# A change to a kernel

A Trainium2 kernel in raw Bass. Each change is traced through the code before it is run; then its result is given, and at the end why.

## The inputs

From the reference program:

~~~python
kernel_name = 'mk_prb_d1_jaxref_r8_01c802'
~~~

The reference program's inputs, by name, type and shape:

~~~text
L0_attn_x: float32 [32, 256, 128]
L0_attn_wq: float32 [128, 1024]
L0_attn_wk: float32 [128, 256]
L0_attn_wv: float32 [128, 256]
L0_attn_wr: float32 [128, 64]
L0_attn_wo: float32 [1024, 128]
L0_ffn_Win: float32 [128, 64]
L0_ffn_bin_: float32 [64]
L0_ffn_W1: float32 [64, 16]
L0_ffn_b1: float32 [64, 16]
L0_ffn_W2: float32 [64, 16]
L0_ffn_b2: float32 [64]
L0_ffn_Wout: float32 [64, 128]
L0_ffn_bout: float32 [128]
~~~

## The kernel

This version passes the check below. Parts that the changes do not touch are left out, as marked.

~~~python
import concourse.bass as bass
from concourse import mybir
from contextlib import ExitStack
import numpy as np
B, N, E = 32, 256, 128
NH, NKV, D, ND = 16, 4, 64, 4
HP = NH // 2
NB = N // 128
F = D // 2
GH = 128 // F
NG = NH // GH
M, INNER = 64, 16
SCALE = float(D) ** -0.5
BIG = 1.0e9
EPS = 1.0e-5
ROUND = 12582912.0
TURN = 6.283185
RING = 4
MIX = 2
TURN_STEP = 7
TRIG_STEP = 12
PARTS = 3
HC = INNER // 2
C_ID, C_BEFORE, C_FREQ, C_COLS = 0, 128, 256, 256 + 2 * NG * 128
def shape_constants():
    c = np.zeros((128, C_COLS), np.float32)
    row, col = np.arange(128)[:, None], np.arange(128)[None, :]
    c[:, C_ID:C_ID + 128] = row == col
    c[:, C_BEFORE:C_BEFORE + 128] = row < col
# ... lines 30 to 39 left out
def routed_attention_block(nc, x, wq, wk, wv, wr, wo, Win, bin_, W1, b1, W2, b2, Wout, bout, consts, out):
    fp32, bf16 = mybir.dt.float32, mybir.dt.bfloat16
    ALU, ACT, AX = mybir.AluOpType, mybir.ActivationFunctionType, mybir.AxisListType
    ctx = ExitStack()
    with ctx:
        def sb(name, shape, dt=fp32):
            return ctx.enter_context(nc.sbuf_tensor(name, shape, dt))
        def sem(name):
            return ctx.enter_context(nc.semaphore(name))
        cst = sb("cst", [128, C_FREQ])
        ident = cst[:, C_ID:C_ID + 128]
        ident_bf = sb("ident_bf", [128, 128], bf16)
        before_bf = sb("before_bf", [128, 128], bf16)
        ones_bf = sb("ones_bf", [128, 128], bf16)
        freq_bf = sb("freq_bf", [PARTS * 2 * NH, 2, NG * 128], bf16)
        quarter = sb("quarter", [128, 1])
        eps = sb("eps", [128, 1])
        ones_row = sb("ones_row", [1, 128])
        wq_sb = sb("wq_sb", [128, NH * D])
        wq_rot = sb("wq_rot", [128, NH * D])
        wk_two = sb("wk_two", [128, NKV, 2, D])
        wk_rot = sb("wk_rot", [128, NKV, 2, D])
        wv_sb = sb("wv_sb", [128, NKV * D])
        wr_sb = sb("wr_sb", [128, NH * ND])
        wo_sb = sb("wo_sb", [128, HP, E])
        win_two = sb("win_two", [128, 2, M])
        wout_two = sb("wout_two", [128, E])
        w2_out = sb("w2_out", [128, HC, E])
        bin_sb = sb("bin_sb", [128, 1])
        b2_sb = sb("b2_sb", [128, 1])
        w1_in = sb("w1_in", [128, INNER])
        b1_in = sb("b1_in", [128, INNER])
        w2_in = sb("w2_in", [128, INNER])
        w1_sb = sb("w1_sb", [128, HC])
        b1_sb = sb("b1_sb", [128, HC])
        w2_sb = sb("w2_sb", [128, HC])
        bout_in = sb("bout_in", [1, E])
# ... lines 77 to 82 left out
        xn = sb("xn", [128, NB, E])
        xnT = sb("xnT", [128, 2, N])
        lg = sb("lg", [128, NB * NH, ND])
        ge0 = sb("ge0", [128, NB * NH, 3])
# ... lines 87 to 90 left out
        mem_bf = sb("mem_bf", [128, NB * NH, ND], bf16)
        low = sb("low", [128, NB * NH, 1])
        slot = sb("slot", [128, 2, NB * NH, ND])
        sel = sb("sel", [128, NB * NH, 2, ND])
        sv = sb("sv", [128, NB * NH, 2])
        se = sb("se", [128, NB * NH, 2])
        smax = sb("smax", [128, NB * NH, 1])
        ssum = sb("ssum", [128, NB * NH, 1])
        wslot = sb("wslot", [128, 2, NB, NH, 2])
        pos_bf = sb("pos_bf", [128, NB, 2, NH], bf16)
        posT = sb("posT", [PARTS * 2 * NH, N], bf16)
        code = sb("code", [64, 2, 2, 2 * N])
        whole = sb("whole", [128, 2 * N])
        cs = sb("cs", [128, 2, NG, 2, 2 * N])
        pair_cs = sb("pair_cs", [128, 2, 2, 2 * N])
        prod_q = sb("prod_q", [128, 2, 2, 2 * N])
        prod_k = sb("prod_k", [128, 2, 2 * N])
        rot = sb("rot", [128, 2, 2, 2 * N])
        qk = sb("qk", [128, 4, 2, 2, 2 * N])
        k_sb = sb("k_sb", [128, 2, 2, N])
        later = sb("later", [128, 2, 768])
        merged = sb("merged", [128, 2, 768])
        neg_max = sb("neg_max", [128, RING, 4])
        total = sb("total", [128, RING, 4])
        exp0 = sb("exp0", [128, 2, 384])
        recip0 = sb("recip0", [128, 2, 2])
        coef1 = sb("coef1", [128, 2, 2])
        scaled = sb("scaled", [128, 2, 384])
        probs = sb("probs", [128, 2, 384])
        probsT = sb("probsT", [128, 4, 384])
        v_sb = sb("v_sb", [128, 2, NB, NKV * D])
        yT = sb("yT", [128, 2, HP, N])
        sT = sb("sT", [128, 2, N])
        hT = sb("hT", [128, HC, N])
        freq_in = pair_cs[0:PARTS * 2 * NH, :, :, :].rearrange("p r c i -> p (r c i)")[:, 0:2 * NG * 128]
        wk_in = prod_q[:, 0, 0, 0:NKV * D]
        st = merged[:, 0, 0:B * NB * 6].rearrange("p (t c) -> p t c", c=6)
        def pb(name):
            return ctx.enter_context(nc.psum_tensor(name, [128, 512], fp32))
        p_near, p_far0, p_far1 = pb("p_near"), pb("p_far0"), pb("p_far1")
        p_exp, p_qk, p_misc, p_pt, p_y = (pb(n) for n in ("p_exp", "p_qk", "p_misc", "p_pt", "p_y"))
        consts_in, weights_in = sem("consts_in"), sem("weights_in")
        x_all_in, norm_step, std_ready = sem("x_all_in"), sem("norm_step"), sem("std_ready")
        norm_sync, weights_made, consts_made = sem("norm_sync"), sem("weights_made"), sem("consts_made")
        zeroed, stats_read = sem("zeroed"), sem("stats_read")
        ffn_step, bias_mm, bias_made = sem("ffn_step"), sem("bias_mm"), sem("bias_made")
        x_ln_in = [sem("x_ln_in0"), sem("x_ln_in1")]
        x_out_in = [sem("x_out_in0"), sem("x_out_in1")]
        stored = [sem("stored0"), sem("stored1")]
        xn_made, xnT_mm, xnT_made = sem("xn_made"), sem("xnT_mm"), sem("xnT_made")
        logits_mm, logits_made, sT_made = sem("logits_mm"), sem("logits_made"), sem("sT_made")
        route_step, mem_made, slot_made, slot_exp = sem("route_step"), sem("mem_made"), sem("slot_made"), sem("slot_exp")
        diff_made, wslot_made = sem("diff_made"), sem("wslot_made")
        pos_mm, pos_sel, pos_made = sem("pos_mm"), sem("pos_sel"), sem("pos_made")
        code_mm, code_made = sem("code_mm"), sem("code_made")
        posT_mm, posT_made = sem("posT_mm"), sem("posT_made")
        v_mm, v_made = sem("v_mm"), sem("v_made")
        turn_mm, whole_made, frac_made, abs_made = sem("turn_mm"), sem("whole_made"), sem("frac_made"), sem("abs_made")
        first_table_made, table_made = sem("first_table_made"), sem("table_made")
        q_mm, k_mm, q_prod, k_prod, k_kept = sem("q_mm"), sem("k_mm"), sem("q_prod"), sem("k_prod"), sem("k_kept")
        rot_made = sem("rot_made")
        qk_in = [sem(f"qk_in{r}") for r in range(4)]
        pair_cs_in = [sem("pair_cs_in0"), sem("pair_cs_in1")]
        near_mm, far0_mm, far1_mm = sem("near_mm"), sem("far0_mm"), sem("far1_mm")
        near_kept, far_kept = sem("near_kept"), sem("far_kept")
        near_merged, far_merged, max_made = sem("near_merged"), sem("far_merged"), sem("max_made")
        near_masked, far_masked = sem("near_masked"), sem("far_masked")
        exp0_made, exp1_made = sem("exp0_made"), sem("exp1_made")
        recip0_made, coef1_step, scaled_made = sem("recip0_made"), sem("coef1_step"), sem("scaled_made")
        probs_made, pt_mm, pt_made = sem("probs_made"), sem("pt_mm"), sem("pt_made")
        y_mm, yT_made = sem("y_mm"), sem("yT_made")
        relu_made = sem("relu_made")
        pe_waited, dve_waited, pool_waited = sem("pe_waited"), sem("dve_waited"), sem("pool_waited")
        out_mm, out_read = sem("out_mm"), sem("out_read")
        WEIGHT_LOADS = 7 + 6 * 2
        x_tok = x.rearrange("b (n p) e -> p b n e", p=128)
        out_tok = out.rearrange("b (n p) e -> p b n e", p=128)
        def wait(eng, s, value):
            if not (isinstance(value, int) and value <= 0):
                eng.wait_ge(s, value)
        def first(b):
            return isinstance(b, int) and b == 0
        def loads_of(b, par):
            return b * 8 + (16 - 8 * par)
        def body(eng, steps, prologue):
            prologue()
            steps(0, 0, True)
            with eng.Fori(0, (B - 2) // 2) as i:
                steps(i * 2 + 1, 1, True)
                steps(i * 2 + 2, 0, True)
            steps(B - 1, 1, False)
        def lagged(b, k, lag):
            g = k - lag
            if g < 0:
                return b - 1, g + NH, not first(b)
            return b, g, g < NH
        def placed(b, hp):
            return qk_in[hp % 4], 64 * (b * 2 + hp // 4 + 1)
        ROTATE = {**{k: ((k // 2 + 2,), ()) if k % 2 == 0 else ((), (k // 2 + 2,)) for k in range(12)},
                  13: ((HP,), (HP,)), 14: ((HP + 1,), ()), 15: ((), (HP + 1,))}
        def rotated(b, k, more):
            hp = {NH - 4: None, NH - 3: HP}.get(k, k // 2 + 2 if k % 2 == 0 else None)
            if hp is None or (hp >= HP and not more):
                return ()
            return ((b, hp),) if hp < HP else ((b + 1, hp - HP),)
        block = ctx.enter_context(nc.Block())
        @block.sync
        def _(sp):
            def load_ln(nb, par):
                wait(sp, xn_made, nb - 1)
                sp.dma_start(x_ln[:, par], x_tok[:, bass.ds(nb, 1)]).then_inc(x_ln_in[par], 16)
            def place(b, hp, par):
                H, r = b * HP + hp, hp % 4
                wait(sp, near_mm, 2 * H - 6)
                if hp == 0:
                    sp.wait_ge(code_made, 2 * b + 2)
                for h in range(2):
                    head = 2 * hp + h
                    c0 = 64 - 64 * h
                    sp.dma_start(qk[c0:c0 + ND, r, :, h, :], code[ND * head:ND * head + ND, par]).then_inc(qk_in[r], 16)
                wait(sp, rot_made, 2 * H + 2)
                for h in range(2):
                    sp.dma_start(qk[64 * h:64 * h + 64, r, :, h, :], rot[64 * h:64 * h + 64, hp % 2]).then_inc(qk_in[r], 16)
            def replicate(b, hp, par):
                H, r = b * HP + hp, hp % 2
                wait(sp, q_prod, H - 1)
                wait(sp, k_prod, H - 1)
                if hp == 0:
                    sp.wait_ge(first_table_made, 2 * b + 2)
                if hp == GH // 2:
                    sp.wait_ge(table_made, 2 * b + 2)
                for h in range(2):
                    rows = cs[64 * (hp % 2) + F * h:64 * (hp % 2) + F * h + F, par, hp // 2]
                    for half in range(2):
                        to = 64 * h + F * half
                        sp.dma_start(pair_cs[to:to + F, r], rows).then_inc(pair_cs_in[r], 16)
            def prologue():
                sp.dma_start(cst[:, :], consts[:, 0:C_FREQ]).then_inc(consts_in, 16)
                sp.dma_start(freq_in, consts[0:PARTS * 2 * NH, C_FREQ:C_COLS]).then_inc(consts_in, 16)
# ... lines 230 to 232 left out
                sp.dma_start(wq_sb[:, :], wq).then_inc(weights_in, 16)
                sp.dma_start(wk_in, wk).then_inc(weights_in, 16)
                sp.dma_start(wv_sb[:, :], wv).then_inc(weights_in, 16)
                sp.dma_start(wr_sb[:, :], wr).then_inc(weights_in, 16)
                sp.dma_start(wo_sb[:, :, :], wo.rearrange("(h p) e -> p h e", p=128)).then_inc(weights_in, 16)
                sp.dma_start(bout_in[:, :], bout.rearrange("(o e) -> o e", o=1)).then_inc(weights_in, 16)
                col = lambda v: v.rearrange("(m o) -> m o", o=1)
                sp.dma_start(b2_sb[0:64, :], col(b2)).then_inc(weights_in, 16)
                for half in range(2):
                    rows = slice(64 * half, 64 * half + 64)
                    sp.dma_start(win_two[:, half, :], Win).then_inc(weights_in, 16)
                    for dst, src in ((w1_in, W1), (b1_in, b1), (w2_in, W2), (wout_two, Wout)):
                        sp.dma_start(dst[rows, :], src).then_inc(weights_in, 16)
                    sp.dma_start(bin_sb[rows, :], col(bin_)).then_inc(weights_in, 16)
                load_ln(0, 0)
                sp.dma_start(x_out[:, 0], x_tok[:, 0:1]).then_inc(x_out_in[0], 16)
                sp.wait_ge(zeroed, 1)
                replicate(0, 0, 0)
                replicate(0, 1, 0)
                place(0, 0, 0)
                replicate(0, 2, 0)
                place(0, 1, 0)
            def steps(b, par, more):
                for k in range(NH):
                    if k == 0 and more:
                        load_ln(b + 1, 1 - par)
                    if k == NH - 1:
                        if not first(b):
                            sp.wait_ge(out_read, b)
                            sp.dma_start(out_tok[:, bass.ds(b - 1, 1)], x_out[:, 1 - par]).then_inc(stored[1 - par], 16)
                        if more:
                            if not first(b):
                                sp.wait_ge(stored[1 - par], loads_of(b - 1, 1 - par))
                            sp.dma_start(x_out[:, 1 - par], x_tok[:, bass.ds(b + 1, 1)]).then_inc(x_out_in[1 - par], 16)
                    if k % 2 == 1:
                        ahead = (k + 5) // 2
                        if ahead < HP:
                            replicate(b, ahead, par)
                        elif more and ahead > HP:
                            replicate(b + 1, ahead - HP, 1 - par)
                        now = (k + 3) // 2
                        if now < HP:
                            place(b, now, par)
                        elif more:
                            place(b + 1, now - HP, 1 - par)
                    if k == NH - 4 and more:
                        replicate(b + 1, 0, 1 - par)
            body(sp, steps, prologue)
            sp.wait_ge(out_read, B)
            sp.dma_start(out_tok[:, B - 1:B], x_out[:, (B - 1) % 2]).then_inc(stored[(B - 1) % 2], 16)
# ... lines 283 to 285 left out
        def _(pe):
            mm = nc.tensor.matmul
            def transpose_x(nb, par):
                pe.wait_ge(xn_made, nb + 1)
                wait(pe, out_read, nb - 2)
                if isinstance(nb, int) and nb == 1:
                    pe.wait_ge(v_made, 1)
                for blk in range(NB):
                    last = nc.tensor.transpose(p_misc[:, 128 * blk:128 * blk + 128], xn[:, blk, :], ident)
                last.then_inc(xnT_mm, 1)
            def logits(nb, par):
                pe.wait_ge(xnT_made, nb + 1)
                for blk in range(NB):
                    mm(p_misc[:, 64 * blk:64 * blk + 64], xnT[:, par, 128 * blk:128 * blk + 128], wr_sb[:, :],
                       start=True, stop=True)
                mm(p_misc[:, 128:384], win_two[:, :, :].rearrange("p a m -> p (a m)"), xnT[:, par],
                   start=True, stop=True).then_inc(logits_mm, 1)
            def values(nb, par):
                pe.wait_ge(frac_made, NG * (nb + 1))
                for blk in range(NB):
                    last = mm(p_misc[:, 256 * blk:256 * blk + 256], xnT[:, par, 128 * blk:128 * blk + 128],
                              wv_sb[:, :], start=True, stop=True)
                last.then_inc(v_mm, 1)
            def positions(nb, par):
                pe.wait_ge(mem_made, nb + 1)
                pe.wait_ge(logits_made, nb + 1)
                pe.wait_ge(sT_made, nb + 1)
                m = mem_bf[:, :, :].rearrange("p (n h) d -> p n (h d)", n=NB)
                mm(p_misc[:, 0:64], before_bf[:, :], m[:, 0], start=True, stop=True)
                mm(p_misc[:, 64:128], ones_bf[:, :], m[:, 0], start=True, stop=False)
                mm(p_misc[:, 64:128], before_bf[:, :], m[:, 1], start=False, stop=True).then_inc(pos_mm, 1)
            def codes(nb, par):
                pe.wait_ge(slot_made, nb + 1)
                pe.wait_ge(pos_sel, nb + 1)
                pe.sem_inc(pe_waited, 1)
                for s in range(2):
                    for blk in range(NB):
                        at = 256 * s + 128 * blk
                        last = nc.tensor.transpose(p_misc[0:64, at:at + 128], slot[:, s, NH * blk:NH * blk + NH, :].rearrange("p h d -> p (h d)"), ident)
                last.then_inc(code_mm, 1)
            def transpose_positions(nb):
                pe.wait_ge(pos_made, nb + 1)
                pe.wait_ge(code_made, 2 * nb + 2)
                for part in range(PARTS):
                    for blk in range(NB):
                        last = mm(p_misc[2 * NH * part:2 * NH * part + 2 * NH, 128 * blk:128 * blk + 128],
                                  pos_bf[:, blk].rearrange("p s h -> p (s h)"), ident_bf[:, :], start=True, stop=True)
                last.then_inc(posT_mm, 1)
            def turn(nb, t):
                if t == 0:
                    pe.wait_ge(posT_made, nb + 1)
                wait(pe, frac_made, NG * nb + t)
                for s in range(2):
                    last = mm(p_misc[:, 256 * s:256 * s + 256], freq_bf[:, s, 128 * t:128 * t + 128], posT[:, :], start=True, stop=True)
                last.then_inc(turn_mm, 1)
            def project_q(b, hp, par):
                H = b * HP + hp
                pe.wait_ge(xnT_made, b + 1)
                if hp % 2 == 0:
                    pe.wait_ge(k_kept, b * NKV + hp // 2 + 1)
                else:
                    pe.wait_ge(q_prod, H)
                mm(p_qk[:, 0:256], wq_sb[:, 128 * hp:128 * hp + 128], xnT[:, par], start=True, stop=True)
                mm(p_qk[:, 256:512], wq_rot[:, 128 * hp:128 * hp + 128], xnT[:, par], start=True, stop=True).then_inc(q_mm, 1)
            def project_k(b, kv, par):
                pe.wait_ge(xnT_made, b + 1)
                wait(pe, q_prod, b * HP + 2 * kv)
                mm(p_qk[:, 0:256], wk_two[:, kv].rearrange("p a d -> p (a d)"), xnT[:, par], start=True, stop=True)
                mm(p_qk[:, 256:512], wk_rot[:, kv].rearrange("p a d -> p (a d)"), xnT[:, par],
                   start=True, stop=True).then_inc(k_mm, 1)
            def scores(b, g):
                G, h, r = b * NH + g, g % 2, (g // 2) % 4
                if h == 0:
                    landed, value = placed(b, g // 2)
                    pe.wait_ge(landed, value)
                q, key = qk[:, r, 0, h, :], qk[:, r, 1, h, :].rearrange("p (t j) -> p t j", t=2)
                for bank, slot_t, free, done in ((p_far1, 1, far_kept, far1_mm), (p_far0, 0, far_merged, far0_mm)):
                    wait(pe, free, G)
                    for s in range(2):
                        last = mm(bank[:, 256 * s:256 * s + 256], q[:, 256 * s + 128:256 * s + 256], key[:, slot_t, :],
                                  start=True, stop=True)
                    last.then_inc(done, 1)
                wait(pe, near_merged, G)
                near = p_near[:, :].rearrange("p (t s j) -> p t s j", t=2, s=2)
                for s in range(2):
                    last = mm(near[:, :, s], q[:, 256 * s:256 * s + 128], key[:, :, 0:128], start=True, stop=True)
                last.then_inc(near_mm, 1)
            def transpose_probs(b, g):
                G = b * NH + g
                pe.wait_ge(probs_made, G + 1)
                wait(pe, pt_made, G)
                for j in range(3):
                    last = nc.tensor.transpose(p_pt[:, 128 * j:128 * j + 128], probs[:, g % 2, 128 * j:128 * j + 128], ident)
                last.then_inc(pt_mm, 1)
            def mix_values(b, hp, par):
                H, vs = b * HP + hp, slice(D * (hp // 2), D * (hp // 2) + D)
                pe.wait_ge(pt_made, 2 * H + 2)
                pe.wait_ge(v_made, b + 1)
                wait(pe, yT_made, H)
                for blk, at, cols in ((0, slice(0, 256), slice(0, 256)), (1, slice(128, 256), slice(256, 384))):
                    for h in range(2):
                        last = mm(p_y[64 * h:64 * h + 64, at], v_sb[:, par, blk, vs], probsT[:, (2 * hp + h) % 4, cols],
                                  start=(blk == 0), stop=(blk == 1))
                last.then_inc(y_mm, 1)
            def project_out(b, par, blk):
                pe.wait_ge(yT_made, HP * b + HP)
                pe.wait_ge(relu_made, HC * b + HC)
                o = p_misc[:, 128 * blk:128 * blk + 128]
                tok = slice(128 * blk, 128 * blk + 128)
                mm(o, ones_row[:, :], bias_row[:, :], start=True, stop=False)
                for c in range(HC):
                    mm(o, hT[:, c, tok], w2_out[:, c, :], start=False, stop=False)
                for hp in range(HP):
                    last = mm(o, yT[:, par, hp, tok], wo_sb[:, hp, :], start=False, stop=(hp == HP - 1))
                last.then_inc(out_mm, 1)
            def prologue():
                pe.wait_ge(consts_in, 32)
                pe.wait_ge(consts_made, 4)
                pe.wait_ge(weights_in, 16 * WEIGHT_LOADS)
                pe.wait_ge(weights_made, 6)
                mm(p_y[0:1, 0:128], b2_sb[0:64, :], wout_two[0:64, :], start=True, stop=True).then_inc(bias_mm, 1)
                transpose_x(0, 0)
                logits(0, 0)
                positions(0, 0)
                codes(0, 0)
                transpose_positions(0)
                for t in range(NG):
                    turn(0, t)
                values(0, 0)
                project_k(0, 0, 0)
                project_q(0, 0, 0)
                project_q(0, 1, 0)
                project_k(0, 1, 0)
                project_q(0, 2, 0)
                pe.wait_ge(bias_made, 1)
            def steps(b, par, more):
                for k in range(NH + (0 if more else MIX + 3)):
                    if k < NH and k % 4 == 3:
                        kv = (k + 5) // 4
                        if kv < NKV:
                            project_k(b, kv, par)
                        elif more:
                            project_k(b + 1, kv - NKV, 1 - par)
                    if k < NH:
                        scores(b, k)
# ... lines 431 to 436 left out
                    if k < NH and k % 2 == 1:
                        hp = (k + 5) // 2
                        if hp < HP:
                            project_q(b, hp, par)
                        elif more:
                            project_q(b + 1, hp - HP, 1 - par)
                    if more and k == 1:
# ... lines 444 to 469 left out
        def _(act):
            fn = nc.scalar.activation
            def keep_xT(nb, par):
                act.wait_ge(xnT_mm, nb + 1)
                wait(act, q_mm, HP * (nb - 1))
                fn(xnT[:, par], p_misc[:, 0:256], ACT.Copy).then_inc(xnT_made, 1)
            def keep_logits(nb, par):
                act.wait_ge(logits_mm, nb + 1)
                wait(act, wslot_made, nb)
                fn(lg[:, :, :].rearrange("p a d -> p (a d)"), p_misc[:, 0:128], ACT.Copy).then_inc(logits_made, 1)
                wait(act, relu_made, HC * (nb - 1))
                fn(sT[:, par], p_misc[:, 128:384], ACT.Identity, bias=bin_sb[:, 0:1]).then_inc(sT_made, 1)
            def keep_values(nb, par):
                act.wait_ge(v_mm, nb + 1)
                wait(act, y_mm, HP * (nb - 1))
                fn(v_sb[:, par].rearrange("p n d -> p (n d)"), p_misc[:, :], ACT.Copy).then_inc(v_made, 1)
            def slot_exps(nb):
                act.wait_ge(diff_made, nb + 1)
                wait(act, wslot_made, nb)
                fn(se[:, :, :], sv[:, :, :], ACT.Exp).then_inc(slot_exp, 1)
            def keep_codes(nb, par):
                act.wait_ge(code_mm, nb + 1)
                for r in range(4):
                    wait(act, qk_in[r], 128 * (nb - 1))
                fn(code[:, par, 0, :], p_misc[0:64, :], ACT.Copy, scale=-1.0, bias=1.0).then_inc(code_made, 1)
                fn(code[:, par, 1, :], p_misc[0:64, :], ACT.Copy, scale=-BIG).then_inc(code_made, 1)
            def keep_positions(nb):
                act.wait_ge(posT_mm, nb + 1)
                wait(act, turn_mm, NG * nb)
                fn(posT[:, :], p_misc[0:PARTS * 2 * NH, 0:256], ACT.Copy).then_inc(posT_made, 1)
            def keep_whole(nb, t):
                act.wait_ge(turn_mm, NG * nb + t + 1)
                wait(act, frac_made, NG * nb + t)
                fn(whole[:, :], p_misc[:, :], ACT.Copy, bias=ROUND).then_inc(whole_made, 1)
            def absolutes(nb, par, t):
                act.wait_ge(frac_made, NG * nb + t + 1)
                fn(cs[:, par, t, 0, :], cs[:, par, t, 1, :], ACT.Abs).then_inc(abs_made, 1)
            def trig(nb, par):
                act.wait_ge(abs_made, NG * (nb + 1))
                for groups, done in ((slice(0, 1), first_table_made), (slice(1, NG), table_made)):
                    cos, sin = cs[:, par, groups, 0, :], cs[:, par, groups, 1, :]
                    fn(cos, cos, ACT.Sin, bias=quarter[:, 0:1], scale=-TURN).then_inc(done, 1)
                    fn(sin, sin, ACT.Sin, scale=-TURN).then_inc(done, 1)
            def relu(b, par, c):
                if c == 0:
                    act.wait_ge(sT_made, b + 1)
                    wait(act, out_mm, NB * b)
                fn(hT[:, c], sT[:, par], ACT.Relu, bias=b1_sb[:, c:c + 1], scale=w1_sb[:, c:c + 1]).then_inc(relu_made, 1)
            def keep_far(b, g):
                G = b * NH + g
                act.wait_ge(far1_mm, G + 1)
                wait(act, far_merged, G - 1)
                fn(later[:, g % 2, 256:768], p_far1[:, :], ACT.Copy).then_inc(far_kept, 1)
            def keep_near(b, g):
                G = b * NH + g
                act.wait_ge(near_mm, G + 1)
                wait(act, near_merged, G - 1)
                fn(later[:, g % 2, 0:256], p_near[:, 256:512], ACT.Copy).then_inc(near_kept, 1)
            def exps(b, g, s):
                G, r = b * NH + g, g % RING
# ... lines 530 to 534 left out
                else:
                    wait(act, probs_made, G)
                    to = p_exp[:, 0:384]
                fn(to[:, 0:128], merged[:, g % 2, 128 * s:128 * s + 128], ACT.Exp,
                   bias=neg_max[:, r, s:s + 1], accum_out=total[:, r, s:s + 1])
                fn(to[:, 128:384], merged[:, g % 2, 256 + 256 * s:512 + 256 * s], ACT.Exp,
                   bias=neg_max[:, r, 2 + s:3 + s], accum_out=total[:, r, 2 + s:3 + s]).then_inc((exp0_made, exp1_made)[s], 1)
            def keep_probsT(b, g):
                G = b * NH + g
                act.wait_ge(pt_mm, G + 1)
                wait(act, y_mm, b * HP + g // 2 - 1)
                fn(probsT[:, g % 4], p_pt[:, 0:384], ACT.Copy).then_inc(pt_made, 1)
            def keep_k(b, kv):
                act.wait_ge(k_mm, b * NKV + kv + 1)
                wait(act, k_prod, b * HP + 2 * kv - 2)
                fn(k_sb[:, kv % 2].rearrange("p c n -> p (c n)"), p_qk[:, :], ACT.Copy).then_inc(k_kept, 1)
            def keep_yT(b, hp, par):
                act.wait_ge(y_mm, b * HP + hp + 1)
                if hp == 0:
                    wait(act, out_mm, NB * (b - 1))
                fn(yT[:, par, hp], p_y[:, 0:256], ACT.Copy).then_inc(yT_made, 1)
            def prologue():
                act.wait_ge(norm_sync, 1)
                fn(vc[:, :], vb[:, :], ACT.Sqrt, bias=eps[:, 0:1]).then_inc(std_ready, 1)
                keep_xT(0, 0)
                keep_logits(0, 0)
                slot_exps(0)
                keep_codes(0, 0)
                keep_positions(0)
                for t in range(NG):
                    keep_whole(0, t)
# ... lines 566 to 571 left out
            def steps(b, par, more):
                for k in range(NH + (0 if more else MIX + 3)):
                    if more and k == 6:
                        slot_exps(b + 1)
                    if k < NH and k % 4 == 3:
                        kv = (k + 5) // 4
                        if kv < NKV:
                            keep_k(b, kv)
                        elif more:
                            keep_k(b + 1, kv - NKV)
                    if k < NH:
                        keep_far(b, k)
# ... lines 584 to 623 left out
        def _(dve):
            tt, ts, stt = nc.vector.tensor_tensor, nc.vector.tensor_scalar, nc.vector.scalar_tensor_tensor
            lgv = lg[:, :, :]
            def norm(nb, par):
                dve.wait_ge(x_ln_in[par], loads_of(nb, par))
                wait(dve, xnT_mm, nb)
                for blk in range(NB):
                    t = nb * NB + blk
                    last = ts(xn[:, blk, :], x_ln[:, par, blk, :], mean[:, bass.ds(t, 1)], rstd[:, bass.ds(t, 1)],
                              ALU.subtract, ALU.mult)
                last.then_inc(xn_made, 1)
            def route(nb, par, stage):
# ... lines 636 to 665 left out
                elif stage == 4:
                    nc.vector.tensor_copy(mem_bf[:, :, :], mem[:, :, :]).then_inc(mem_made, 1)
                    nc.vector.tensor_copy(slot[:, 0, :, 0:1], mem[:, :, 0:1])
                    tt(slot[:, 0, :, 1:2], mem[:, :, 1:2], mem[:, :, 0:1], ALU.is_gt)
                    tt(low[:, :, :], mem[:, :, 0:1], mem[:, :, 1:2], ALU.add).then_inc(route_step, 1)
                elif stage == 5:
                    tt(slot[:, 0, :, 2:3], mem[:, :, 2:3], low[:, :, :], ALU.is_gt).then_inc(route_step, 1)
                elif stage == 6:
                    tt(slot[:, 1], mem[:, :, :], slot[:, 0], ALU.subtract).then_inc(route_step, 1)
                elif stage == 7:
                    tt(sel[:, :, 0, :], slot[:, 0], lgv, ALU.mult).then_inc(slot_made, 1)
                    tt(sel[:, :, 1, :], slot[:, 1], lgv, ALU.mult).then_inc(route_step, 1)
                elif stage == 8:
                    nc.vector.tensor_reduce(sv[:, :, :], sel[:, :, :, :], AX.X, ALU.add).then_inc(route_step, 1)
# ... lines 680 to 687 left out
                elif stage == 13:
                    w = wslot[:, par].rearrange("p n h s -> p (n h) s")
                    tt(w, se[:, :, :], ssum[:, :, :].broadcast_to([128, NB * NH, 2]), ALU.mult).then_inc(wslot_made, 1)
                elif stage == 14:
                    pos = p_misc[:, 0:128].rearrange("p (a d) -> p a d", d=ND)
                    tt(sel[:, :, 0, :], pos, slot[:, 0], ALU.mult)
                    tt(sel[:, :, 1, :], pos, slot[:, 1], ALU.mult).then_inc(pos_sel, 1)
                elif stage == 15:
                    with nc.allow_low_precision(reason="positions are integers below 256, exact in bf16"):
# ... lines 697 to 700 left out
            def fractions(nb, par, t):
                if t == 0:
                    wait(dve, k_prod, HP * (nb - 1))
                    wait(dve, q_prod, HP * (nb - 1))
                dve.wait_ge(whole_made, NG * nb + t + 1)
                stt(cs[:, par, t, 1, :], whole[:, :], -ROUND, p_misc[:, :], ALU.add, ALU.subtract).then_inc(frac_made, 1)
            def multiply_q(b, hp):
                H = b * HP + hp
                dve.wait_ge(pair_cs_in[hp % 2], 64 * (b * (HP // 2) + hp // 2 + 1))
                dve.wait_ge(q_mm, H + 1)
                wait(dve, rot_made, 2 * H - 3)
                tt(prod_q[:, hp % 2].rearrange("p c (s i) -> p c s i", s=2),
                   p_qk[:, :].rearrange("p (c o i) -> p c o i", c=2, o=1).broadcast_to([128, 2, 2, N]),
                   pair_cs[:, hp % 2].rearrange("p c (s i) -> p c s i", s=2), ALU.mult).then_inc(q_prod, 1)
            def merge_far(b, g):
                G, r = b * NH + g, g % 2
                dve.wait_ge(far0_mm, G + 1)
                dve.wait_ge(far_kept, G + 1)
                wait(dve, exp1_made, G - 1)
                dve.sem_inc(dve_waited, 1)
                tt(merged[:, r, 256:768], p_far0[:, :], later[:, g % 2, 256:768], ALU.max).then_inc(far_merged, 1)
            def merge_near(b, g):
                G, r = b * NH + g, g % 2
                dve.wait_ge(near_kept, G + 1)
                wait(dve, exp1_made, G - 1)
                tt(merged[:, r, 0:256], p_near[:, 0:256], later[:, g % 2, 0:256], ALU.max).then_inc(near_merged, 1)
            def largest(b, g, far):
                G, r = b * NH + g, g % RING
                dve.wait_ge((near_masked, far_masked)[far], G + 1)
                cols = slice(256, 768) if far else slice(0, 256)
                nc.vector.tensor_reduce(neg_max[:, r, 2 * far:2 * far + 2], merged[:, g % 2, cols].rearrange("p (s j) -> p s j", s=2),
                                        AX.X, ALU.max, negate=True).then_inc(max_made, 1)
            def invert0(b, g):
                G = b * NH + g
                dve.wait_ge(exp0_made, G + 1)
                wait(dve, scaled_made, 2 * G - 2)
                nc.vector.reciprocal(recip0[:, g % 2], total[:, g % RING].rearrange("p (n s) -> p s n", s=2)[:, 0]).then_inc(recip0_made, 1)
            def invert1(b, g):
                G = b * NH + g
                dve.wait_ge(exp1_made, G + 1)
                nc.vector.reciprocal(p_exp[:, 384:386], total[:, g % RING].rearrange("p (n s) -> p s n", s=2)[:, 1]).then_inc(coef1_step, 1)
            def weigh1(b, g, par):
                dve.wait_ge(coef1_step, 2 * (b * NH + g) + 1)
                tt(coef1[:, g % 2], p_exp[:, 384:386], wslot[:, par, :, g, 1], ALU.mult).then_inc(coef1_step, 1)
            def combine(b, g):
                G, r = b * NH + g, g % 2
                dve.wait_ge(coef1_step, 2 * G + 2)
                dve.wait_ge(scaled_made, 2 * G + 2)
                wait(dve, pt_mm, G - 1)
                dve.sem_inc(dve_waited, 1)
                stt(probs[:, r, 0:128], p_exp[:, 0:128], coef1[:, r, 0:1], scaled[:, r, 0:128], ALU.mult, ALU.add)
                stt(probs[:, r, 128:384], p_exp[:, 128:384], coef1[:, r, 1:2], scaled[:, r, 128:384], ALU.mult, ALU.add).then_inc(probs_made, 1)
            def add_residual(b, par):
                dve.wait_ge(out_mm, NB * (b + 1))
                dve.wait_ge(x_out_in[par], loads_of(b, par))
                tt(x_out[:, par], p_misc[:, 0:256].rearrange("p (n e) -> p n e", n=NB), x_out[:, par], ALU.add).then_inc(out_read, 1)
            def prologue():
# ... lines 758 to 775 left out
                def step(ins):
                    c[0] += 1
                    ins.then_inc(norm_step, 1)
                    dve.wait_ge(norm_step, c[0])
# ... lines 780 to 785 left out
                step(stt(va[:, :], va[:, :], E / 4.0, vb[:, :], ALU.mult, ALU.add))
                ts(vb[:, :], va[:, :], 1.0 / E, None, ALU.mult).then_inc(norm_sync, 1)
                dve.wait_ge(norm_sync, 1)
                step(ts(va[:, :], vb[:, :], EPS, None, ALU.add))
# ... lines 790 to 815 left out
            ROUTE = {3: (0, 1, 2, 3, 4), 4: (5, 6, 7, 8, 9), 5: (14, 15, 10), 6: (11, 12, 13)}
            def between(b, par, more, k, point):
                if k == 14 and point == 0 and not first(b):
                    add_residual(b - 1, 1 - par)
                if more:
                    if k == 1 and point == 0:
                        norm(b + 1, 1 - par)
                    stages = ROUTE.get(k, ())
                    if point < len(stages):
                        route(b + 1, 1 - par, stages[point])
                    if TURN_STEP < k <= TURN_STEP + NG and point == 3:
                        fractions(b + 1, 1 - par, k - TURN_STEP - 1)
# ... lines 828 to 844 left out
                    if earlier:
                        invert0(pb, before)
                    between(b, par, more, k, 3)
                    if k < NH:
                        merge_near(b, k)
                        for rb, hp in rotated(b, k, more):
                            multiply_q(rb, hp)
                    between(b, par, more, k, 4)
            body(dve, steps, prologue)
            add_residual(B - 1, (B - 1) % 2)
        @block.gpsimd
        def _(pool):
            tt, ts = nc.gpsimd.tensor_tensor, nc.gpsimd.tensor_scalar
            def multiply_k(b, hp):
                H, kv = b * HP + hp, hp // 2
                pool.wait_ge(k_kept, b * NKV + kv + 1)
                pool.wait_ge(pair_cs_in[hp % 2], 64 * (b * (HP // 2) + hp // 2 + 1))
                wait(pool, rot_made, 2 * H)
                tt(prod_k[:, :, :].rearrange("p c (s i) -> p c s i", s=2),
                   k_sb[:, kv % 2].rearrange("p c (o i) -> p c o i", o=1).broadcast_to([128, 2, 2, N]),
                   pair_cs[:, hp % 2].rearrange("p c (s i) -> p c s i", s=2), ALU.mult).then_inc(k_prod, 1)
            def add_rotated(b, hp, what):
                H, r = b * HP + hp, hp % 2
                landed, value = placed(b, hp - 2)
                wait(pool, landed, value)
                pool.wait_ge((q_prod, k_prod)[what], H + 1)
                parts = (prod_q[:, r], prod_k)[what]
                tt(rot[:, r, what], parts[:, 0], parts[:, 1], ALU.add).then_inc(rot_made, 1)
            def causal(b, g, far):
                G, r = b * NH + g, g % 2
                pool.wait_ge((near_merged, far_merged)[far], G + 1)
                pool.sem_inc(pool_waited, 1)
                rows = merged[:, r, 256:768] if far else merged[:, r, 0:256]
                at = rows.rearrange("p (s j) -> p s j", s=2)[:, :, 128 * far:128 * far + 128]
                nc.gpsimd.affine_select(out=at, in_=at, pattern=[[0, 2], [-1, 128]], compare_op=ALU.is_ge, fill=low_fill, base=0,
                                        channel_multiplier=1).then_inc((near_masked, far_masked)[far], 1)
            def scale(b, g, par):
                G, r = b * NH + g, g % 2
                pool.wait_ge(recip0_made, G + 1)
                wait(pool, probs_made, G - 1)
                pool.sem_inc(pool_waited, 1)
                for n, cols in ((0, slice(0, 128)), (1, slice(128, 384))):
                    ts(scaled[:, r, cols], exp0[:, r, cols], recip0[:, r, n:n + 1], wslot[:, par, n, g, 0:1], ALU.mult, ALU.mult).then_inc(scaled_made, 1)
            def prologue():
                nc.gpsimd.memset(qk[:, :, :, :, :], 0.0).then_inc(zeroed, 1)
                pool.wait_ge(weights_in, 16 * WEIGHT_LOADS)
                halves = lambda t: t.rearrange("p (h c f) -> p h c f", c=2, f=F)
                q_from, q_to = halves(wq_sb[:, :]), halves(wq_rot[:, :])
                ts(q_to[:, :, 0], q_from[:, :, 1], -SCALE, None, ALU.mult).then_inc(weights_made, 1)
                ts(q_to[:, :, 1], q_from[:, :, 0], SCALE, None, ALU.mult).then_inc(weights_made, 1)
                k_from = halves(wk_in)
                both = lambda v: v.rearrange("p h (o f) -> p h o f", o=1).broadcast_to([128, NKV, 2, v.shape[-1]])
                nc.gpsimd.tensor_copy(wk_two[:, :, :, :], both(wk_in.rearrange("p (h d) -> p h d", h=NKV))).then_inc(weights_made, 1)
                ts(wk_rot[:, :, :, 0:F], both(k_from[:, :, 1]), -1.0, None, ALU.mult).then_inc(weights_made, 1)
                nc.gpsimd.tensor_copy(wk_rot[:, :, :, F:D], both(k_from[:, :, 0])).then_inc(weights_made, 1)
                pool.wait_ge(weights_made, 5)
                ts(wq_sb[:, :], wq_sb[:, :], SCALE, None, ALU.mult).then_inc(weights_made, 1)
                for hp in range(2):
                    multiply_k(0, hp)
                    add_rotated(0, hp, 0)
                    add_rotated(0, hp, 1)
            def steps(b, par, more):
                for k in range(NH + (0 if more else 1)):
                    products, sums = ROTATE.get(k, ((), ()))
                    there = lambda hp: hp < HP or more
                    pair = lambda hp: (b, hp) if hp < HP else (b + 1, hp - HP)
                    for hp in products:
                        if there(hp):
                            multiply_k(*pair(hp))
                    if k != NH - 3:
                        for hp in sums:
# ... lines 916 to 922 left out
                    if earlier:
                        scale(lb, g, par if k >= 1 else 1 - par)
                    if k == NH - 3:
                        for hp in sums:
                            if there(hp):
                                add_rotated(*pair(hp), 0)
                                add_rotated(*pair(hp), 1)
            low_fill = pool.to_reg(-BIG)
            body(pool, steps, prologue)
_INS = ["L0_attn_x", "L0_attn_wq", "L0_attn_wk", "L0_attn_wv", "L0_attn_wr", "L0_attn_wo", "L0_ffn_Win", "L0_ffn_bin_",
        "L0_ffn_W1", "L0_ffn_b1", "L0_ffn_W2", "L0_ffn_b2", "L0_ffn_Wout", "L0_ffn_bout"]
def kernel(**inputs):
# ... lines 935 to 940 left out
    for name in _INS:
        a = _np.ascontiguousarray(inputs[name])
        arrays[f"in_{name}_dram"] = a
        args.append(nc.dram_tensor(f"in_{name}_dram", a.shape, _mybir.dt.from_np(a.dtype), kind="ExternalInput").ap())
    arrays["shape_constants"] = shape_constants()
    args.append(nc.dram_tensor("shape_constants", (128, C_COLS), _mybir.dt.float32, kind="ExternalInput").ap())
    args.append(nc.dram_tensor("out_0_dram", (B, N, E), _mybir.dt.float32, kind="ExternalOutput").ap())
# ... lines 948 to 951 left out
~~~

## The check

Each version is built for the chip and then run in the instruction-level simulator with its race detector on. The run must end, and the outputs must be finite and agree with the reference within bounds. A version can fail by a data race, a semaphore race, a deadlock, NaN or inf, wrong values, a read of memory that it has not written, or a refusal by the build. The simulator fills memory that was never written with NaN and refuses most reads of bytes that still belong to an earlier tile.

## Change 1, to the kernel above

~~~diff
--- before.py
+++ after.py
@@ -58,7 +58,6 @@
         wq_sb = sb("wq_sb", [128, NH * D])
         wq_rot = sb("wq_rot", [128, NH * D])
         wk_two = sb("wk_two", [128, NKV, 2, D])
-        wk_rot = sb("wk_rot", [128, NKV, 2, D])
         wv_sb = sb("wv_sb", [128, NKV * D])
         wr_sb = sb("wr_sb", [128, NH * ND])
         wo_sb = sb("wo_sb", [128, HP, E])
@@ -108,6 +107,7 @@
         rot = sb("rot", [128, 2, 2, 2 * N])
         qk = sb("qk", [128, 4, 2, 2, 2 * N])
         k_sb = sb("k_sb", [128, 2, 2, N])
+        k_neg = sb("k_neg", [128, N])
         later = sb("later", [128, 2, 768])
         merged = sb("merged", [128, 2, 768])
         neg_max = sb("neg_max", [128, RING, 4])
@@ -149,6 +149,7 @@
         first_table_made, table_made = sem("first_table_made"), sem("table_made")
         q_mm, k_mm, q_prod, k_prod, k_kept = sem("q_mm"), sem("k_mm"), sem("q_prod"), sem("k_prod"), sem("k_kept")
         rot_made = sem("rot_made")
+        k_turned = sem("k_turned")
         qk_in = [sem(f"qk_in{r}") for r in range(4)]
         pair_cs_in = [sem("pair_cs_in0"), sem("pair_cs_in1")]
         near_mm, far0_mm, far1_mm = sem("near_mm"), sem("far0_mm"), sem("far1_mm")
@@ -211,6 +212,12 @@
                 wait(sp, rot_made, 2 * H + 2)
                 for h in range(2):
                     sp.dma_start(qk[64 * h:64 * h + 64, r, :, h, :], rot[64 * h:64 * h + 64, hp % 2]).then_inc(qk_in[r], 16)
+            def turn_keys(b, kv):
+                sp.wait_ge(k_kept, b * NKV + kv + 1)
+                for h in range(2):
+                    low, high = slice(64 * h, 64 * h + F), slice(64 * h + F, 64 * h + D)
+                    sp.dma_start(k_sb[low, kv % 2, 1], k_neg[high, :]).then_inc(k_turned, 16)
+                    sp.dma_start(k_sb[high, kv % 2, 1], k_sb[low, kv % 2, 0]).then_inc(k_turned, 16)
             def replicate(b, hp, par):
                 H, r = b * HP + hp, hp % 2
                 wait(sp, q_prod, H - 1)
@@ -247,8 +254,10 @@
                 load_ln(0, 0)
                 sp.dma_start(x_out[:, 0], x_tok[:, 0:1]).then_inc(x_out_in[0], 16)
                 sp.wait_ge(zeroed, 1)
+                turn_keys(0, 0)
                 replicate(0, 0, 0)
                 replicate(0, 1, 0)
+                turn_keys(0, 1)
                 place(0, 0, 0)
                 replicate(0, 2, 0)
                 place(0, 1, 0)
@@ -264,6 +273,12 @@
                             if not first(b):
                                 sp.wait_ge(stored[1 - par], loads_of(b - 1, 1 - par))
                             sp.dma_start(x_out[:, 1 - par], x_tok[:, bass.ds(b + 1, 1)]).then_inc(x_out_in[1 - par], 16)
+                    if k % 4 == 3:
+                        kv = (k + 5) // 4
+                        if kv < NKV:
+                            turn_keys(b, kv)
+                        elif more:
+                            turn_keys(b + 1, kv - NKV)
                     if k % 2 == 1:
                         ahead = (k + 5) // 2
                         if ahead < HP:
@@ -350,9 +365,7 @@
             def project_k(b, kv, par):
                 pe.wait_ge(xnT_made, b + 1)
                 wait(pe, q_prod, b * HP + 2 * kv)
-                mm(p_qk[:, 0:256], wk_two[:, kv].rearrange("p a d -> p (a d)"), xnT[:, par], start=True, stop=True)
-                mm(p_qk[:, 256:512], wk_rot[:, kv].rearrange("p a d -> p (a d)"), xnT[:, par],
-                   start=True, stop=True).then_inc(k_mm, 1)
+                mm(p_qk[:, 0:256], wk_two[:, kv].rearrange("p a d -> p (a d)"), xnT[:, par], start=True, stop=True).then_inc(k_mm, 1)
             def scores(b, g):
                 G, h, r = b * NH + g, g % 2, (g // 2) % 4
                 if h == 0:
@@ -402,7 +415,7 @@
                 pe.wait_ge(consts_in, 32)
                 pe.wait_ge(consts_made, 4)
                 pe.wait_ge(weights_in, 16 * WEIGHT_LOADS)
-                pe.wait_ge(weights_made, 6)
+                pe.wait_ge(weights_made, 4)
                 mm(p_y[0:1, 0:128], b2_sb[0:64, :], wout_two[0:64, :], start=True, stop=True).then_inc(bias_mm, 1)
                 transpose_x(0, 0)
                 logits(0, 0)
@@ -547,7 +560,9 @@
             def keep_k(b, kv):
                 act.wait_ge(k_mm, b * NKV + kv + 1)
                 wait(act, k_prod, b * HP + 2 * kv - 2)
-                fn(k_sb[:, kv % 2].rearrange("p c n -> p (c n)"), p_qk[:, :], ACT.Copy).then_inc(k_kept, 1)
+                wait(act, k_turned, 64 * (b * NKV + kv))
+                fn(k_neg[:, :], p_qk[:, 0:256], ACT.Copy, scale=-1.0)
+                fn(k_sb[:, kv % 2, 0], p_qk[:, 0:256], ACT.Copy).then_inc(k_kept, 1)
             def keep_yT(b, hp, par):
                 act.wait_ge(y_mm, b * HP + hp + 1)
                 if hp == 0:
@@ -857,7 +872,7 @@
             tt, ts = nc.gpsimd.tensor_tensor, nc.gpsimd.tensor_scalar
             def multiply_k(b, hp):
                 H, kv = b * HP + hp, hp // 2
-                pool.wait_ge(k_kept, b * NKV + kv + 1)
+                pool.wait_ge(k_turned, 64 * (b * NKV + kv + 1))
                 pool.wait_ge(pair_cs_in[hp % 2], 64 * (b * (HP // 2) + hp // 2 + 1))
                 wait(pool, rot_made, 2 * H)
                 tt(prod_k[:, :, :].rearrange("p c (s i) -> p c s i", s=2),
@@ -892,12 +907,9 @@
                 q_from, q_to = halves(wq_sb[:, :]), halves(wq_rot[:, :])
                 ts(q_to[:, :, 0], q_from[:, :, 1], -SCALE, None, ALU.mult).then_inc(weights_made, 1)
                 ts(q_to[:, :, 1], q_from[:, :, 0], SCALE, None, ALU.mult).then_inc(weights_made, 1)
-                k_from = halves(wk_in)
                 both = lambda v: v.rearrange("p h (o f) -> p h o f", o=1).broadcast_to([128, NKV, 2, v.shape[-1]])
                 nc.gpsimd.tensor_copy(wk_two[:, :, :, :], both(wk_in.rearrange("p (h d) -> p h d", h=NKV))).then_inc(weights_made, 1)
-                ts(wk_rot[:, :, :, 0:F], both(k_from[:, :, 1]), -1.0, None, ALU.mult).then_inc(weights_made, 1)
-                nc.gpsimd.tensor_copy(wk_rot[:, :, :, F:D], both(k_from[:, :, 0])).then_inc(weights_made, 1)
-                pool.wait_ge(weights_made, 5)
+                pool.wait_ge(weights_made, 3)
                 ts(wq_sb[:, :], wq_sb[:, :], SCALE, None, ALU.mult).then_inc(weights_made, 1)
                 for hp in range(2):
                     multiply_k(0, hp)
~~~

### Trace

1. Hunks in order.
 - `wk_rot` (4·2·64·4 = 2048 bytes per partition) goes; `k_neg` [128, 256] fp32 (1024 bytes) comes.
 - Semaphore `k_turned` is new.
 - SP gains `turn_keys`: four DMAs from `k_neg` and `k_sb` half 0 into `k_sb` half 1.
 - It is called in the SP prologue for kv 0 and 1, and in `steps` at k = 3, 7, 11, 15, ahead of `replicate` and `place`.
 - `project_k` keeps only its first matmul, on `p_qk[:, 0:256]`.
 - The PE prologue waits for `weights_made` 4 instead of 6.
 - `keep_k` waits on `k_turned`, writes `k_neg`, then `k_sb` half 0.
 - `multiply_k` waits on `k_turned` instead of `k_kept`.
 - The Pool prologue drops two `wk_rot` writes and waits for 3 instead of 5.

2. Values. Before, `wk_rot[..., 0:F]` was minus the upper half of wk, and `wk_rot[..., F:D]` was the lower half. The projection puts each output column of the weights on a partition, doubled for h = 0 and 1. So half 1 should hold −k[32..63] on rows 0..31 and k[0..31] on rows 32..63 of each 64. For h = 1, `low` is 64:96 and `high` is 96:128. The DMAs give `k_sb[64:96, ·, 1] <- k_neg[96:128]` and `k_sb[96:128, ·, 1] <- k_sb[64:96, ·, 0]`. Sign and direction match, and wk carries no SCALE. Both sides are [32, 256] fp32, so there is no cast on the SP queue, and partitions come from dim 0. Names `low` and `high` are local to the function and do not disturb the tensor `low`.

3. Weight counts. Pool increments: `wq_rot` first half 1, second half 2, `wk_two` 3, then `wait_ge(weights_made, 3)`, in-place `wq_sb` 4. PE waits for 4, so all four writes are complete. The in-place write follows both reads of `wq_sb`. `wk_in` aliases `prod_q`; the first `multiply_q` waits for `q_mm`, which follows PE's wait for 4, and so follows the `wk_two` read. Printed lines hold no other `weights_made` wait; parts of the DVE and ACT prologues are left out.

4. Is `k_neg` complete when SP reads it? Its ACTIVATE has no increment, but the next ACTIVATE on the same engine carries `k_kept`. The Trainium skill's PSUM page calls the ScalarE queue strict FIFO and says an update attached to an engine instruction fires on its completion; the first ACTIVATE therefore precedes the second. The pair has no data dependence on one another: both read `p_qk[:, 0:256]` and write different tensors. `turn_keys` waits for `k_kept` ≥ b·4+kv+1. Closed by that wait.

5. Can `k_neg`, a single buffer, be overwritten under a DMA? Run kv = 0: the wait value is 0 and is skipped. SP issues four DMAs after `k_kept` 1, total 64. kv = 1: ACT waits for `k_turned` 64, all four landed. kv = 2: 128. For b = 1, kv = 0: 256, equal to four turns. For b = 31, kv = 3: 64·127 = 8128. Each turn's increments can start only after `k_kept` of that turn, which follows ACT's wait for the previous turn. So two turns never overlap on the semaphore. The skill's DMA page warns about DMAs sharing one semaphore with intermediate thresholds; here the threshold is the full sum of the four in flight, so no early increments from a later turn can fill it.

6. Reuse of `k_sb[kv % 2]`. `keep_k` waits for `k_prod` b·8+2kv−2. At b = 0, kv = 2 that is 2: products hp 0 and 1, both readers of slot 0, are done. At b = 1, kv = 0 it is 6: hp 4 and 5 of kv = 2 are done. The DMA write of half 1 comes after `k_kept`, hence after the same wait. Old DMA reads of half 0 are closed by `k_turned`. The fourth DMA reads half 0 of `low` rows while the other writes half 1, with no shared bytes.

7. Does Pool see both halves? `multiply_k` for hp 0 and 1 waits for 64, hp 2 and 3 for 128. Half 0: ACT write, `k_kept`, SP wait, DMA issue, DMA increments, Pool wait. Half 1 lands with those increments. The first read follows the first write, so no NaN arises there.

8. `p_qk`. Even `project_q` waits for `k_kept` of its kv, after both ACT reads. `project_k` waits for `q_prod` b·8+2kv, after DVE's reads. The now unwritten columns 256:512 are not read by `keep_k`; `multiply_q` reads them only after `project_q` writes them with `start=True`. Other engines on that bank remain separated by the same waits.

9. Does SP deadlock in the prologue? SP order: turn 0, replicate 0, replicate 1, turn 1, place 0, replicate 2, place 1. Turn 0 needs `k_kept` 1, from `project_k(0, 0)`, which needs nothing from a replicate. `project_q(0, 1)` needs `q_prod` 1, which needs replicate 0, issued after turn 0. `project_k(0, 1)` needs `q_prod` 2, which needs replicate 1, issued before turn 1. `rot_made` 2H−3 is −1 at H = 1 and is skipped. `keep_k(0, 1)` needs `k_turned` 64, from turn 0. Then turn 1 proceeds. Pool reaches `rot_made` 4 with `k_turned` 64, so both places proceed. Replicate 2 waits for `q_prod` 1 and `k_prod` 1. The exact ACT order in the prologue lies in left-out lines.

10. Does SP deadlock in the loop? At k = 3, turn (b, 2) needs PE's `project_k` at k = 3, which needs `q_prod` 4, so `multiply_q(b, 3)` at DVE k = 2. That needs replicate 3, issued at SP k = 1, and `project_q(b, 3)` at PE k = 1. Scores up to g = 5 need only places up to hp 2, issued by k = 1. Replicate 4 and place 3, behind the turn, serve `multiply_q` at k = 4 and scores 6. Pool's `multiply_k(b, 4)` at k = 4 is the turn's first user.

11. k = 7: `q_prod` 6 needs replicate 5 from SP k = 5, and place 3 for scores 6 from k = 3. k = 11: turn (b+1, 0) needs `q_prod` 8(b+1), hp 7 at DVE k = 10, replicate 7 from SP k = 9; its first user is Pool at k = 13. k = 15: turn (b+1, 1) needs `q_prod` 8(b+1)+2, made at DVE k = 14, fed by replicate (b+1, 1) from SP k = 13 and scores 14 from place 7 at k = 11. The output store and `x_out` load before it wait on `out_read` b, from DVE k = 14, and do not need the turn. Its user is Pool at the next k = 0.

12. Last batch: `more` is false, so k = 11 and 15 issue no turn, and ACT and PE likewise skip the next batch's keys. k = 3 and 7 still match `keep_k` one for one. ACT's step has `keep_k` before `keep_far`, so apart from PE's `project_k` of the same step it relies only on earlier-step work; the exps lines are partly left out but unchanged by the diff.

13. Space shrinks by 1024 bytes, one semaphore more. ACT `Copy` with a scale from PSUM into fp32 SBUF is a form of `keep_codes`.

14. Weighing: no fault was met. The riskiest access is SP's read of single-buffered `k_neg`, closed by `wait(act, k_turned, 64 * (b * NKV + kv))` and the `k_kept` wait in `turn_keys`. The residual risk is a left-out wait on `weights_made` or an unforeseen prologue order. The forecast is a pass.

Verdict before the run: it passes the check (chance of passing: 87 in 100).

### Result

The version passed the check. It also gave the right result on a Trainium2 chip.

## Why change 1 passed

A near version deadlocked:

~~~text
DeadlockException: Deadlock detected!
simulate(): machine quiescent with 16 timeline(s) still parked — deadlock:
  Core 0: SP waits for ACT, ACT waits for PE, PE waits for DVE, DVE waits for SP.
  The program has branches, so an instruction said to be still to come may never run.
  Core 0: SP is stuck at I-86 (DMACopy, kernel.py:219): k_kept (Sem150) is 1 and must be >= 2. ACT I-2738 (Activation, kernel.py:565) would add 1, but comes 2 instructions after I-2736, where ACT is stuck; 14 more instructions would add to it.
[cut]
~~~

From that version to this one:

~~~diff
--- before.py
+++ after.py
@@ -256,7 +256,7 @@
                 sp.wait_ge(zeroed, 1)
                 turn_keys(0, 0)
-                turn_keys(0, 1)
                 replicate(0, 0, 0)
                 replicate(0, 1, 0)
+                turn_keys(0, 1)
                 place(0, 0, 0)
                 replicate(0, 2, 0)
~~~

The easiest place to break is the SP prologue. `turn_keys(0, 1)` blocks that in-order queue on `k_kept` 2, which `keep_k(0, 1)` gives only after `project_k(0, 1)`. That projection waits for `q_prod` 2, and PE meets `project_q(0, 1)` earlier, waiting for `q_prod` 1. Both counts come from `multiply_q`, which needs `pair_cs_in` from `replicate(0, 0, 0)` and `replicate(0, 1, 0)`.

The passing order issues those two replicates before `turn_keys(0, 1)`, so the counts can be reached. In the near version both turns came first. Its message shows the ring SP, ACT, PE, DVE, SP, with SP at a DMACopy where `k_kept` is 1 and must be 2. DVE waiting for SP is likely the wait on `pair_cs_in`, since the cut message does not name that semaphore.

The deciding rule comes from the code and the message: a queue must not block on a result that needs a transfer placed later on that same queue. `turn_keys(0, 0)` may come first, because `project_k(0, 0)` needs no replicate.

The single `k_neg` is kept by `wait(act, k_turned, 64 * (b * NKV + kv))`: each turn adds 4 · 16 = 64, and the next turn cannot start before `keep_k` has seen the whole sum.

The trace in hindsight. The forecast was right. Step 9 decided it: it walked SP's prologue order and found both replicates issued before `turn_keys(0, 1)`, the exact order the near version breaks. Steps 10 and 11 carried the same check into the loop, and their counts hold on recounting. Step 9 rested on left-out lines for ACT's prologue order, and step 3 for other waits on `weights_made`; the passing run settles both for the simulator, and the right result on the chip agrees. Step 14 named the reuse of `k_neg` as the riskiest access, which is closed as it says; the near run shows that the SP order was at least as fragile.

To carry over. When blocking waits are added to an in-order DMA queue, trace each wait's producer back through the other engines and confirm that every transfer it needs stands earlier on that queue, first in the prologue and then in each loop step.
